# A change to a kernel

A Trainium2 kernel in Tile for eight cores. Each change is traced through the code before it is run; then its result is given, and at the end why.

## The inputs

From the reference program:

~~~python
kernel_name = 'mk_xattn_ffn_d2_seqx_r4_4dfbb6'
~~~

The reference program's inputs, by name, type and shape, before any split over the cores:

~~~text
x: bfloat16 [4, 512, 512]
ctx_2048: bfloat16 [4, 512, 512]
L0_xattn_Wi: bfloat16 [1536, 16]
L0_xattn_bi: bfloat16 [16]
L0_xattn_Wf: bfloat16 [1536, 16]
L0_xattn_bf: bfloat16 [16]
L0_xattn_ln_scale: bfloat16 [512]
L0_ffn_router_w: bfloat16 [16, 512]
L0_ffn_e_bias: bfloat16 [16]
L0_ffn_gate_up_proj: bfloat16 [16, 384, 512]
L0_ffn_down_proj: bfloat16 [16, 512, 192]
L0_ffn_shared_gate_w: bfloat16 [192, 512]
L0_ffn_shared_up_w: bfloat16 [192, 512]
L0_ffn_shared_down_w: bfloat16 [512, 192]
L1_ffn_w_gate: bfloat16 [2048, 512]
L1_ffn_w_up: bfloat16 [2048, 512]
L1_ffn_w_down: bfloat16 [512, 2048]
~~~

## The kernel

This version passes the check below.

~~~python
import math
import ml_dtypes
import numpy as np
from concourse import bass, mybir
from concourse.replica_groups import get_cc_xor_peer_info
BF = mybir.dt.bfloat16
F32 = mybir.dt.float32
FH = mybir.dt.float16
ACT = mybir.ActivationFunctionType
OP = mybir.AluOpType
AX = mybir.AxisListType
ALL8 = [list(range(8))]
BATCH = ("core_a", "core_b")
EIGHT = ("core_a", "core_b", "hbm")
BIG = 1.0e30
QS = 1.0 / math.sqrt(32.0)
LQS = math.log(QS)
def input_shard_spec():
    return {
        "x": (BATCH, None, None),
        "ctx_2048": (BATCH, None, None),
        "L0_ffn_gate_up_proj": (EIGHT, None, None),
        "L0_ffn_down_proj": (EIGHT, None, None),
        "L1_ffn_w_gate": (EIGHT, None),
        "L1_ffn_w_up": (EIGHT, None),
        "L1_ffn_w_down": (None, EIGHT),
    }
def kernel(tc, ins, outs):
    nc = tc.nc
    V, S, G, T, Y = nc.vector, nc.scalar, nc.gpsimd, nc.tensor, nc.sync
    out = outs[0]
    cst = np.zeros((128, 128 + 128 + 132 + 16 + 16), np.float32)
    cst[:, 0:128] = np.eye(128)
    t_i, s_i = np.meshgrid(np.arange(128), np.arange(128), indexing="ij")
    cst[:, 128:256] = np.where(t_i <= s_i, 0.0, -BIG)
    ctr = np.eye(128, dtype=np.float32)
    for j in range(4):
        cst[32 * j:32 * j + 32, 256 + 33 * j:256 + 33 * j + 33] = 1.0
        ctr[32 * j:32 * j + 32, 32 * j:32 * j + 32] -= 1.0 / 32
    for j in range(3):
        cst[32 * j:32 * j + 16, 388:404] = np.eye(16)
    cst[:, 404:420] = -cst[:, 388:404]
    cst_d = nc.inline_tensor(cst.astype(ml_dtypes.bfloat16), name="cst_bf")
    csh_d = nc.inline_tensor(np.concatenate([np.eye(128, dtype=np.float32), ctr], 1).astype(np.float16), name="cst_fh")
    id_d = nc.inline_tensor(np.eye(16, dtype=np.float32), name="id_f")
    flag_d = nc.inline_tensor(np.array([[-BIG] * 16, [0.0] * 16], np.float32), name="flag_f")
    import contextlib
    es = contextlib.ExitStack()
    with es:
        P = es.enter_context(tc.sbuf_pool(name="main", bufs=1))
        W2 = es.enter_context(tc.sbuf_pool(name="work", bufs=2))
        W3 = es.enter_context(tc.sbuf_pool(name="work3", bufs=3))
        PT = es.enter_context(tc.psum_pool(name="pt", bufs=2))
        PM = es.enter_context(tc.psum_pool(name="pm", bufs=4))
        PA = es.enter_context(tc.psum_pool(name="pa", bufs=1))
        l0 = contextlib.ExitStack()
        P0 = l0.enter_context(tc.sbuf_pool(name="l0", bufs=1))
        def ps_t(shape, dt=BF):
            return PT.tile(shape, dt, name="pst", tag="pst")
        def ps_m(shape):
            return PM.tile(shape, F32, name="psm", tag="psm")
        S.preload_act_table_set("natural_log_exp_and_others")
        h = Y.partition_id() % 2
        own = bass.ds(h * 256, 256)
        oth = bass.ds((1 - h) * 256, 256)
        xs = P.tile([128, 4, 512], BF, name="xs")
        cx = P.tile([128, 4, 512], BF, name="cx")
        cb = P.tile([128, 420], BF, name="cb")
        ch = P0.tile([128, 256], FH, name="ch")
        idf = P0.tile([16, 16], F32, name="idf")
        flag = P0.tile([16, 1], F32, name="flag")
        def rows2(t):
            return t.rearrange("(b p) e -> p b e", p=128)
        wn = P0.tile([128, 12, 2, 16], BF, name="wn")
        bif = P0.tile([48, 1], BF, name="bif")
        S.dma_start(out=ch[:], in_=csh_d[:])
        S.dma_start(out=wn[:, :, 0, :], in_=ins["L0_xattn_Wi"][:, :].rearrange("(k p) n -> p k n", p=128))
        S.dma_start(out=wn[:, :, 1, :], in_=ins["L0_xattn_Wf"][:, :].rearrange("(k p) n -> p k n", p=128))
        Y.dma_start(out=xs[:, 0:2, :], in_=rows2(ins["x"][0, oth, :]))
        Y.dma_start(out=xs[:, 2:4, :], in_=rows2(ins["x"][0, own, :]))
        Y.dma_start(out=cx[:, 0:2, :], in_=rows2(ins["ctx_2048"][0, oth, :]))
        Y.dma_start(out=cx[:, 2:4, :], in_=rows2(ins["ctx_2048"][0, own, :]))
        S.dma_start(out=cb[:], in_=cst_d[:])
        G.dma_start(out=bif[0:16, :], in_=ins["L0_xattn_bi"][:].rearrange("(n o) -> n o", o=1))
        G.dma_start(out=bif[32:48, :], in_=ins["L0_xattn_bf"][:].rearrange("(n o) -> n o", o=1))
        G.dma_start(out=idf[:], in_=id_d[:])
        Y.dma_start(out=flag[:], in_=flag_d[bass.ds(h, 1), :].rearrange("o e -> e o"))
        ident = cb[:, 0:128]
        maskneg = cb[:, 128:256]
        bdm = cb[:, 256:388]
        selp = cb[:, 388:404]
        seln = cb[:, 404:420]
        identh = ch[:, 0:128]
        ctr_h = ch[:, 128:256]
        gn = P.tile([128, 3, 2, 512], BF, name="gn")
        gu = ins["L0_ffn_gate_up_proj"]
        def gsl(e, lo, n):
            return gu[e, :, :].rearrange("(two i) h -> i two h", two=2)[lo:lo + n, :, :]
        Y.dma_start(out=gn[:, 0, :, :], in_=gsl(0, 0, 128))
        dn = P.tile([128, 4, 2, 192], BF, name="dn")
        for e in range(2):
            Y.dma_start(out=dn[:, :, e, :], in_=rows2(ins["L0_ffn_down_proj"][e, :, :]))
        Y.dma_start(out=gn[0:64, 1, :, :], in_=gsl(0, 128, 64))
        Y.dma_start(out=gn[64:128, 1, :, :], in_=gsl(1, 0, 64))
        Y.dma_start(out=gn[:, 2, :, :], in_=gsl(1, 64, 128))
        lns = P.tile([128, 512], BF, name="lns")
        Y.dma_start(out=lns[:], in_=ins["L0_xattn_ln_scale"][:].partition_broadcast(128))
        rw_n = P.tile([16, 512], BF, name="rw_n")
        Y.dma_start(out=rw_n[:], in_=ins["L0_ffn_router_w"][:, :])
        eb = P.tile([128, 16], BF, name="eb")
        Y.dma_start(out=eb[:], in_=ins["L0_ffn_e_bias"][:].partition_broadcast(128))
        sg_n = P.tile([128, 2, 2, 512], BF, name="sg_n")
        for i, nm in enumerate(("L0_ffn_shared_gate_w", "L0_ffn_shared_up_w")):
            Y.dma_start(out=sg_n[:, 0, i, :], in_=ins[nm][0:128, :])
            Y.dma_start(out=sg_n[0:64, 1, i, :], in_=ins[nm][128:192, :])
        sd_n = P.tile([128, 4, 192], BF, name="sd_n")
        Y.dma_start(out=sd_n[:], in_=rows2(ins["L0_ffn_shared_down_w"][:, :]))
        fg_n = P.tile([128, 2, 2, 512], BF, name="fg_n")
        Y.dma_start(out=fg_n[:, :, 0, :], in_=rows2(ins["L1_ffn_w_gate"][:, :]))
        Y.dma_start(out=fg_n[:, :, 1, :], in_=rows2(ins["L1_ffn_w_up"][:, :]))
        fd_n = P.tile([128, 4, 256], BF, name="fd_n")
        Y.dma_start(out=fd_n[:], in_=rows2(ins["L1_ffn_w_down"][:, :]))
        nhalf = P.tile([128, 1], F32, name="nhalf")
        G.memset(nhalf[:], -0.5)
        eps6 = P.tile([128, 1], F32, name="eps6")
        G.memset(eps6[:], 1e-6)
        one = P.tile([128, 1], FH, name="one")
        G.memset(one[:], 1.0)
        eps5 = P.tile([128, 1], F32, name="eps5")
        G.memset(eps5[:], 1e-5)
        AM3 = P0.tile([128, 2, 256], BF, name="AM3")
        G.memset(AM3[:], 0.0)
        wg = P0.tile([128, 8, 48], FH, name="wg")
        G.memset(wg[:], 0.0)
        vaug = P0.tile([128, 4, 16, 33], FH, name="vaug")
        G.memset(vaug[:, :, :, 32:33], 1.0)
        bff = P0.tile([48, 1], F32, name="bff")
        bff2 = P0.tile([16, 1], F32, name="bff2")
        G.tensor_copy(bff[0:16, :], bif[0:16, :])
        G.tensor_copy(bff[32:48, :], bif[32:48, :])
        G.tensor_add(bff2[:], bff[0:16, :], flag[:])
        for i in range(2):
            o = 32 * i
            G.tensor_add(wg[:, 4:8, o:o + 16], wn[:, 4:8, i, :], wn[:, 8:12, i, :])
        for i in range(2):
            o = 32 * i
            G.tensor_copy(wg[:, 0:4, o:o + 16], wn[:, 0:4, i, :])
        def ln_stats(src, eps=1e-5):
            st = W2.tile([128, 6], F32, name="st", bufs=4)
            mv = W2.tile([128, 2], F32, name="mv", bufs=4)
            V.bn_stats(st[:], src)
            V.bn_aggr(mv[:], st[:])
            rs = W2.tile([128, 1], F32, name="rs", bufs=4)
            V.tensor_scalar(mv[:, 1:2], mv[:, 1:2], eps, None, OP.add)
            G.tensor_tensor(rs[:], mv[:, 1:2], nhalf[:], OP.pow)
            return mv[:, 0:1], rs[:, 0:1]
        def ln_stats_act(src):
            st = W2.tile([128, 6], F32, name="st", bufs=4)
            mv = W2.tile([128, 2], F32, name="mv", bufs=4)
            V.bn_stats(st[:], src)
            V.bn_aggr(mv[:], st[:])
            rs = W2.tile([128, 1], F32, name="rs", bufs=4)
            S.activation(rs[:], mv[:, 1:2], ACT.Ln, bias=eps5[:, 0:1])
            S.activation(rs[:], rs[:], ACT.Exp, scale=-0.5)
            return mv[:, 0:1], rs[:, 0:1]
        xn = P0.tile([128, 4, 512], FH, name="xn")
        xnT = P0.tile([128, 4, 512], FH, name="xnT")
        cxT = P.tile([128, 4, 512], FH, name="cxT")
        def cp(eng, dst, src):
            (V.tensor_copy if eng is V else S.copy)(dst, src)
        def trp(src, dt=FH, pool=None, p=None):
            p = p or PM.tile([128, 4, 128], dt, name="psm", tag="psm") if pool else ps_t([128, 4, 128], dt)
            for k in range(4):
                T.transpose(p[:, k, :], src[:, k * 128:k * 128 + 128], identh if dt == FH else ident)
            return p
        def tr4(dst, src, dt=FH, ev=None):
            cp(ev, dst, trp(src, dt)[:])
        def hd(t):
            return t.rearrange("p (h d) -> p h d", d=32)
        def blk(t, b):
            return t[:, :, b * 128:b * 128 + 128]
        mst = {}
        def stats(b):
            st = W2.tile([128, 6], F32, name="st", bufs=4)
            mv = W2.tile([128, 2], F32, name="mv", bufs=4)
            V.bn_stats(st[:], xs[:, b, :])
            V.bn_aggr(mv[:], st[:])
            mst[b] = mv
        def rstd(b):
            rs = W2.tile([128, 1], F32, name="rs", bufs=4)
            S.activation(rs[:], mst[b][:, 1:2], ACT.Ln, bias=eps5[:, 0:1])
            S.activation(rs[:], rs[:], ACT.Exp, scale=-0.5)
            mst[b] = (mst[b], rs)
        def norm(b):
            mv, rs = mst[b]
            V.tensor_scalar(xn[:, b, :], xs[:, b, :], mv[:, 0:1], rs[:, 0:1], OP.subtract, OP.mult)
        gps = [ps_m([48, 256]) for _ in range(2)]
        def gates(hf):
            cs = slice(256 * hf, 256 * hf + 256)
            for n, k in enumerate((4, 5, 6, 7, 0, 1, 2, 3)):
                src = xnT if k < 4 else cxT
                T.matmul(gps[hf][:], lhsT=wg[:, k, :], rhs=src[:, k % 4, cs],
                         start=(n == 0), stop=(n == 7))
        la = P0.tile([48, 512], F32, name="la")
        lm = P0.tile([48, 512], F32, name="lm")
        Fc = P0.tile([16, 512], F32, name="Fc")
        av = P0.tile([16, 512], F32, name="av")
        Mx = P0.tile([16, 512], F32, name="Mx")
        def lsig(hf):
            cs = slice(256 * hf, 256 * hf + 256)
            S.activation(la[32:48, cs], gps[hf][32:48, :], ACT.Abs, bias=bff[32:48, :])
            S.activation(la[32:48, cs], la[32:48, cs], ACT.Exp, scale=-1.0)
            S.activation(la[32:48, cs], la[32:48, cs], ACT.Ln, bias=1.0)
        def minf(hf):
            cs = slice(256 * hf, 256 * hf + 256)
            V.tensor_scalar(lm[32:48, cs], gps[hf][32:48, :], bff[32:48, :], 0.0, OP.add, OP.min)
        def fcum(hf):
            cs = slice(256 * hf, 256 * hf + 256)
            V.tensor_tensor_scan(Fc[:, cs], lm[32:48, cs], la[32:48, cs], Fc[:, 255:256] if hf else 0.0,
                                 OP.add, OP.subtract)
        def avals(hf):
            cs = slice(256 * hf, 256 * hf + 256)
            V.scalar_tensor_tensor(av[:, cs], gps[hf][0:16, :], (bff[0:16, :] if hf else bff2[0:16, :]), Fc[:, cs],
                                   OP.add, OP.subtract)
        def mcum(hf):
            cs = slice(256 * hf, 256 * hf + 256)
            V.tensor_tensor_scan(Mx[:, cs], av[:, cs], av[:, cs], Mx[:, 255:256] if hf else -3.0e38,
                                 OP.max, OP.max)
        def center(b):
            vp = ps_t([128, 512], F32)
            for k in range(4):
                T.matmul(vp[:, k * 128:k * 128 + 128], lhsT=cxT[:, k, b * 128:b * 128 + 128], rhs=ctr_h,
                         start=True, stop=True)
            return vp
        def center_ev(b, vp, ev):
            cp(ev, vaug[:, b, :, 0:32], hd(vp[:]))
        def tr_g(gsrc, usrc, n=128, p=None):
            p = p or ps_t([128, 8, 128])
            for k in range(4):
                T.transpose(p[:, k, 0:n], gsrc[:, k * 128:k * 128 + 128], ident[0:n, 0:n])
            for k in range(4):
                T.transpose(p[:, 4 + k, 0:n], usrc[:, k * 128:k * 128 + 128], ident[0:n, 0:n])
            return p
        def tr_d(dsrc, n=128):
            p2 = ps_t([128, 4, 128])
            for k in range(4):
                T.transpose(p2[0:n, k, :], dsrc[:, k, :], ident)
            return p2
        def tr_unit(dst, gsrc, usrc, dsrc, n=128, ev=None):
            ev = ev or (S, V)
            p = tr_g(gsrc, usrc, n)
            cp(ev[0], dst[:, 0:8, 0:n], p[:, :, 0:n])
            p2 = tr_d(dsrc, n)
            cp(ev[1], dst[0:n, 8:12, :], p2[0:n, :, :])
        NU = 5
        wt = [W3.tile([128, 12, 128], BF, name=f"wt{u}", tag="wt") for u in range(NU)]
        wa = [P.tile([128, 8, 1536], BF, name=f"wa{u}") for u in range(3)]
        dflat = dn[:].rearrange("p b e i -> p b (e i)")
        def usrcs(u):
            if u < 3:
                return gn[:, u, 0, :], gn[:, u, 1, :], dflat[:, :, u * 128:u * 128 + 128]
            j = u - 3
            return fg_n[:, j, 0, :], fg_n[:, j, 1, :], fd_n[:, :, j * 128:j * 128 + 128]
        def bcast(cc, sem, u):
            inc = cc.remote_dma_broadcast_einops(
                wa[u][:], wt[u][:].rearrange("p a b -> p (a b)"), remote_sem=sem, repeat="R p f -> S p R f")
            cc.wait_inc(sem, inc, acquire=[wa[u][:]])
        def send(cc, sem, u, ev=None):
            g, up, d = usrcs(u)
            tr_unit(wt[u], g, up, d, ev=ev)
            bcast(cc, sem, u)
        nR = P0.tile([16, 2], F32, name="nR")
        qb = P0.tile([16, 2], F32, name="qb")
        E = P0.tile([16, 8, 128], F32, name="E")
        Ef = E[:].rearrange("n a b -> n (a b)")
        fm = P0.tile([16, 256], F32, name="fm")
        tmp = P0.tile([48, 2, 256], F32, name="tmp")
        ET = P0.tile([128, 8, 16], F32, name="ET")
        kw = P0.tile([128, 3, 16, 32], FH, name="kw")
        qs = P0.tile([128, 3, 16, 32], FH, name="qs")
        qsT = P0.tile([128, 3, 4, 128], FH, name="qsT")
        Sm = P0.tile([128, 2, 4, 132], FH, name="Sm")
        x1 = P.tile([128, 2, 512], F32, name="x1")
        CT = P0.tile([128, 2, 4, 4, 128], FH, name="CT")
        def et(lo, hi):
            etp = ps_t([128, hi - lo, 16], F32)
            for k in range(lo, hi):
                T.transpose(etp[:, k - lo, :], E[:, k, :], idf[:])
            return etp
        def et_ev(lo, hi, etp):
            V.tensor_copy(ET[:, lo:hi, :], etp[:])
        def eb3(k):
            return ET[:, k, :].unsqueeze(2).to_broadcast([128, 16, 32])
        def kscale(k, eng):
            eng.tensor_tensor(kw[:, k], hd(cx[:, k, :]), eb3(k), OP.mult)
        def qscale(j, eng):
            eng.tensor_tensor(qs[:, j], hd(xn[:, 2 + (j > 0), :]), eb3(3 + j), OP.mult)
        def qtr(j, ev):
            tr4(qsT[:, j], qs[:, j].rearrange("p h d -> p (h d)"), FH, ev)
        def state(j, ks):
            for hf in range(2):
                sps = ps_t([128, 2, 132], F32)
                for kk in range(2):
                    kb = 2 * hf + kk
                    for k in ks:
                        T.matmul(
                            sps[:, kk, :],
                            lhsT=kw[:, k, 4 * kb:4 * kb + 4, :].rearrange("p h d -> p (h d)"),
                            rhs=vaug[:, k, 4 * kb:4 * kb + 4, :].rearrange("p h d -> p (h d)"),
                            start=(k == ks[0]), stop=(k == ks[-1]))
                V.tensor_tensor(Sm[:, j, 2 * hf:2 * hf + 2, :], sps[:],
                                bdm.unsqueeze(1).to_broadcast([128, 2, 132]), OP.mult)
        def dexp(b, i):
            tk = slice(b * 128, b * 128 + 128)
            dps = ps_m([128, 4, 128])
            T.matmul(dps[:], lhsT=ident, rhs=maskneg.unsqueeze(1).to_broadcast([128, 4, 128]),
                     start=True, stop=False)
            T.matmul(dps[:], lhsT=AM3[:, 0, tk],
                     rhs=selp.rearrange("p (j i) -> p i j", i=4)[:, i, :].unsqueeze(2).to_broadcast([128, 4, 128]),
                     start=False, stop=False)
            for j in range(4):
                hh = 4 * j + i
                T.matmul(dps[:, j, :], lhsT=seln[:, hh:hh + 1].to_broadcast([128, 128]), rhs=AM3[:, 1, tk],
                         start=False, stop=(j == 3))
            return dps
        def dact(dps):
            Dt = W3.tile([128, 4, 128], FH, name="Dt")
            S.activation(Dt[:], dps[:], ACT.Exp)
            return Dt
        def qkmm(b, i):
            ok = slice(256 + b * 128, 256 + b * 128 + 128)
            qk = ps_m([128, 4, 128])
            rows = slice(32 * i, 32 * i + 32)
            for j in range(4):
                T.matmul(qk[:, j, :], lhsT=cxT[rows, j, ok], rhs=xnT[rows, j, ok], start=True, stop=True)
            return qk
        def cmul(b, i, qk, Dt):
            V.scalar_tensor_tensor(CT[:, b, i], qk[:], QS, Dt[:], OP.mult, OP.mult)
        def combine(b):
            hps = [PA.tile([128, 8, 33], F32, name=f"acc{hf}", tag=f"acc{hf}") for hf in range(2)]
            for kb in range(4):
                hq = hps[kb // 2][:, 4 * (kb % 2):4 * (kb % 2) + 4, :]
                T.matmul(hq, lhsT=qsT[:, b, kb, :], rhs=Sm[:, 0, kb, :], start=(kb % 2 == 0), stop=False)
                if b == 1:
                    T.matmul(hq, lhsT=qsT[:, 2, kb, :], rhs=Sm[:, 1, kb, :], start=False, stop=False)
            for i in range(4):
                for kb in range(4):
                    hh = 4 * kb + i
                    T.matmul(hps[hh // 8][:, hh % 8, :], lhsT=CT[:, b, i, kb, :], rhs=vaug[:, 2 + b, hh, :],
                             start=False, stop=(i == 3 and kb % 2 == 1))
            return hps
        dens = [W2.tile([128, 16], F32, name="den") for _ in range(2)]
        vars_ = [W2.tile([128, 16], F32, name="var") for _ in range(2)]
        sqs = [W2.tile([128, 16, 32], F32, name="sq", bufs=1)] * 2
        def fin_sq(b, hps):
            for hf in range(2):
                hs = slice(8 * hf, 8 * hf + 8)
                S.activation(sqs[b][:, hs, :], hps[hf][:, :, 0:32], ACT.Square)
                S.activation(dens[b][:, hs], hps[hf][:, :, 32], ACT.Abs)
        def fin_var(b):
            den, var = dens[b], vars_[b]
            for hf in range(2):
                hs = slice(8 * hf, 8 * hf + 8)
                V.tensor_reduce(var[:, hs], sqs[b][:, hs, :], AX.X, OP.add)
            V.scalar_tensor_tensor(den[:], den[:], 1e-6, ET[:, 6 + b, :], OP.add, OP.max)
            V.scalar_tensor_tensor(den[:], den[:], 1e-6, den[:], OP.mult, OP.mult)
            V.scalar_tensor_tensor(var[:], var[:], 1.0 / 32, den[:], OP.mult, OP.add)
        def fin_rs(b):
            var = vars_[b]
            S.activation(var[:], var[:], ACT.Ln)
            S.activation(var[:], var[:], ACT.Exp, scale=-0.5)
        def fin_x(b, hps, lo):
            for hf in (1, 0):
                hs = slice(8 * hf, 8 * hf + 8)
                V.tensor_tensor(hd(x1[:, b, :])[:, hs, :], hps[hf][:, :, 0:32],
                                vars_[b][:, hs].unsqueeze(2).to_broadcast([128, 8, 32]), OP.mult)
            for eng, c in ((G, slice(lo, 512)), (V, slice(0, lo))):
                if c.start < c.stop:
                    eng.tensor_tensor(x1[:, b, c], x1[:, b, c], lns[:, c], OP.mult)
                    eng.tensor_tensor(x1[:, b, c], x1[:, b, c], xs[:, 2 + b, c], OP.add)
        y1T = P.tile([128, 4, 256], BF, name="y1T")
        y1lT = P.tile([128, 4, 256], BF, name="y1lT")
        yls = [W2.tile([128, 512], BF, name="yl") for _ in range(2)]
        yhs = [W2.tile([128, 512], BF, name="yh") for _ in range(2)]
        ysc = {}
        def y_stats(b):
            ysc[b] = ln_stats_act(x1[:, b, :])
        def y_hi(b):
            V.tensor_scalar(yhs[b][:], x1[:, b, :], ysc[b][0], ysc[b][1], OP.subtract, OP.mult)
        yfs = {}
        def y_f(b, eng):
            yfs[b] = W2.tile([128, 512], F32, name="yf")
            eng.tensor_scalar(yfs[b][:], x1[:, b, :], ysc[b][0], ysc[b][1], OP.subtract, OP.mult)
        def y_lo(b, eng):
            eng.tensor_sub(yls[b][:], yfs[b][:], yhs[b][:])
        ws = P.tile([128, 2, 12, 128], BF, name="ws")
        rwT = P.tile([128, 4, 16], BF, name="rwT")
        ca = contextlib.ExitStack()
        cca = ca.enter_context(tc.collective(replica_groups=ALL8, shared_outs=[wa[u][:] for u in range(3)], sems=3))
        EN = mybir.EngineType
        ms = contextlib.ExitStack()
        ms.enter_context(tc.manual_schedule(engines={EN.PE, EN.Activation, EN.DVE}))
        fz = P0.tile([128, 512], BF, name="fz")
        V.memset(fz[:], 0.0)
        wup = PA.tile([128, 512], F32, name="acc0", tag="acc0")
        def fill(n, w=512):
            for _ in range(n):
                T.matmul(wup[:, 0:w], lhsT=fz[:, 0:128], rhs=fz[:, 0:w], start=True, stop=True)
        def fill2(n, w=512):
            wf = ps_t([128, 512], F32)
            for _ in range(n):
                T.matmul(wf[:, 0:w], lhsT=fz[:, 0:128], rhs=fz[:, 0:w], start=True, stop=True)
        def fill3(n, w=512):
            wf = ps_m([128, 512])
            for _ in range(n):
                T.matmul(wf[:, 0:w], lhsT=fz[:, 0:128], rhs=fz[:, 0:w], start=True, stop=True)
        fill(13)
        stats(0)
        stats(1)
        rstd(0)
        norm(0)
        rstd(1)
        p0 = trp(xn[:, 0, :], pool=PM)
        cp(S, blk(xnT, 0), p0[:])
        stats(2)
        norm(1)
        pc0 = trp(cx[:, 0, :], BF)
        pc1 = trp(cx[:, 1, :], BF)
        cp(S, blk(cxT, 0), pc0[:])
        fill(1)
        p1 = trp(xn[:, 1, :], pool=PM)
        pc2 = trp(cx[:, 2, :], BF)
        pc3 = trp(cx[:, 3, :], BF, p=PA.tile([128, 4, 128], BF, name="acc1", tag="acc1"))
        stats(3)
        rstd(2)
        rstd(3)
        norm(2)
        cp(S, blk(cxT, 1), pc1[:])
        norm(3)
        cp(V, blk(xnT, 1), p1[:])
        fill(1)
        p2 = trp(xn[:, 2, :], pool=PM)
        p3 = trp(xn[:, 3, :], pool=PM)
        cp(S, blk(cxT, 2), pc2[:])
        cp(V, blk(cxT, 3), pc3[:])
        cp(V, blk(xnT, 2), p2[:])
        cp(V, blk(xnT, 3), p3[:])
        gates(0)
        lsig(0)
        minf(0)
        gates(1)
        c0 = center(0)
        lsig(1)
        fcum(0)
        minf(1)
        avals(0)
        u0 = usrcs(0)
        pu0 = tr_g(u0[0], u0[1], p=PA.tile([128, 8, 128], BF, name="acc1", tag="acc1"))
        fill(4)
        center_ev(0, c0, S)
        c1 = center(1)
        fcum(1)
        mcum(0)
        avals(1)
        center_ev(1, c1, S)
        G.tensor_copy(AM3[0:16, 0, :], av[:, 256:512])
        G.tensor_sub(tmp[32:48, 0], av[:, 256:512], AM3[0:16, 0, :])
        G.tensor_copy(AM3[32:48, 0, :], tmp[32:48, 0])
        G.tensor_sub(AM3[64:80, 0, :], tmp[32:48, 0], AM3[32:48, 0, :])
        mcum(1)
        pd0 = tr_d(u0[2])
        fill(5)
        cp(S, wt[0][:, 8:12, :], pd0[:])
        V.tensor_copy(AM3[0:16, 1, :], Mx[:, 256:512])
        V.tensor_scalar(qb[:], Mx[:].rearrange("n (a b) -> n a b", b=128)[:, 1:3, 127], LQS, None, OP.add)
        V.tensor_sub(tmp[32:48, 1], Mx[:, 256:512], AM3[0:16, 1, :])
        V.tensor_scalar(nR[:], Mx[:].rearrange("n (a b) -> n a b", b=128)[:, 1:3, 127], -1.0, None, OP.mult)
        V.tensor_copy(AM3[32:48, 1, :], tmp[32:48, 1])
        S.activation(Ef[:, 384:640], Mx[:, 256:512], ACT.Exp, bias=qb[:, 0:1], scale=-1.0)
        V.tensor_sub(AM3[64:80, 1, :], tmp[32:48, 1], AM3[32:48, 1, :])
        S.activation(Ef[:, 0:256], av[:, 0:256], ACT.Exp, bias=nR[:, 0:1])
        S.activation(Ef[:, 256:384], av[:, 256:384], ACT.Exp, bias=nR[:, 1:2])
        S.activation(Ef[:, 640:768], Mx[:, 384:512], ACT.Exp, bias=qb[:, 1:2], scale=-1.0)
        qk = {}
        qk[0] = qkmm(0, 0)
        fill(2)
        d0 = dexp(0, 0)
        eq = et(0, 6)
        cp(V, wt[0][:, 0:8, :], pu0[:])
        bcast(cca, cca.sems[0], 0)
        et_ev(0, 6, eq)
        kscale(0, G)
        kscale(1, G)
        qscale(0, G)
        kscale(2, G)
        qscale(1, G)
        qscale(2, G)
        Dts = {0: dact(d0)}
        d1 = dexp(0, 1)
        qk[1] = qkmm(0, 1)
        cmul(0, 0, qk[0], Dts[0])
        V.tensor_add(fm[:], Fc[:, 256:512], Mx[:, 256:512])
        Dts[1] = dact(d1)
        d2 = dexp(0, 2)
        S.activation(Ef[:, 768:1024], fm[:], ACT.Exp, scale=-1.0)
        u1 = usrcs(1)
        pu1 = tr_g(u1[0], u1[1], p=PA.tile([128, 8, 128], BF, name="acc1", tag="acc1"))
        qk[2] = qkmm(0, 2)
        cmul(0, 1, qk[1], Dts[1])
        Dts[2] = dact(d2)
        c2 = center(2)
        cp(V, wt[1][:, 0:8, :], pu1[:])
        d3 = dexp(0, 3)
        qk[3] = qkmm(0, 3)
        cmul(0, 2, qk[2], Dts[2])
        center_ev(2, c2, S)
        Dts[3] = dact(d3)
        state(0, (0, 1))
        c3 = center(3)
        d0 = dexp(1, 0)
        qk[0] = qkmm(1, 0)
        cmul(0, 3, qk[3], Dts[3])
        center_ev(3, c3, S)
        qtr(0, S)
        Dts[0] = dact(d0)
        d1 = dexp(1, 1)
        en = et(6, 8)
        et_ev(6, 8, en)
        V.tensor_scalar(ET[:, 6:8, :], ET[:, 6:8, :], 1e-6, None, OP.add)
        h0 = combine(0)
        cmul(1, 0, qk[0], Dts[0])
        qk[1] = qkmm(1, 1)
        state(1, (2,))
        fin_sq(0, h0)
        Dts[1] = dact(d1)
        d2 = dexp(1, 2)
        cmul(1, 1, qk[1], Dts[1])
        fin_var(0)
        qk[2] = qkmm(1, 2)
        qtr(1, S)
        Dts[2] = dact(d2)
        d3 = dexp(1, 3)
        cmul(1, 2, qk[2], Dts[2])
        fin_rs(0)
        qk[3] = qkmm(1, 3)
        qtr(2, S)
        Dts[3] = dact(d3)
        fin_x(0, h0, 0)
        cmul(1, 3, qk[3], Dts[3])
        pd1 = tr_d(u1[2])
        cp(S, wt[1][:, 8:12, :], pd1[:])
        bcast(cca, cca.sems[1], 1)
        h1 = combine(1)
        fin_sq(1, h1)
        fin_var(1)
        fill3(3)
        y_stats(0)
        u2 = usrcs(2)
        pu2 = tr_g(u2[0], u2[1])
        fin_rs(1)
        fill3(2)
        pd2 = tr_d(u2[2])
        fin_x(1, h1, 352)
        y_hi(0)
        y_f(0, G)
        y_lo(0, G)
        cp(S, wt[2][:, 0:8, :], pu2[:])
        cp(S, wt[2][:, 8:12, :], pd2[:])
        bcast(cca, cca.sems[2], 2)
        ca.close()
        fill3(2)
        pws = tr_g(sg_n[:, 0, 0, :], sg_n[:, 0, 1, :])
        cp(S, ws[:, 0, 0:8, :], pws[:])
        fill3(2)
        pwd = tr_d(sd_n[:, :, 0:128])
        y_stats(1)
        y_hi(1)
        cp(S, ws[:, 0, 8:12, :], pwd[:])
        fill3(1)
        ty0 = trp(yhs[0][:], BF)
        cp(S, blk(y1T, 0), ty0[:])
        S.preload_act_table_set("silu_and_others")
        y_f(1, V)
        tr4(blk(y1T, 1), yhs[1][:], BF, V)
        y_lo(1, V)
        tr_unit(ws[:, 1], sg_n[0:64, 1, 0, :], sg_n[0:64, 1, 1, :], sd_n[:, :, 128:192], n=64, ev=(V, V))
        pr = ps_t([128, 4, 16])
        for k in range(4):
            T.transpose(pr[:, k, :], rw_n[:, k * 128:k * 128 + 128], ident[0:16, 0:16])
        V.tensor_copy(rwT[:], pr[:])
        ms.close()
        l0.close()
        P1 = es.enter_context(tc.sbuf_pool(name="late", bufs=1, reuse_waits="tile"))
        wa.append(P1.tile([128, 8, 1536], BF, name="wa3"))
        wa.append(wa[0])
        cw = P.tile([128, 2, 16], BF, name="cw")
        cw1 = P.tile([128, 2, 16, 64], BF, name="cw1")
        def route():
            lg = ps_m([128, 2, 16])
            for b in range(2):
                tr4(blk(y1lT, b), yls[b][:], BF, S)
                for q in range(2):
                    src = y1T if q == 0 else y1lT
                    for k in range(4):
                        T.matmul(lg[:, b, :], lhsT=src[:, k, b * 128:b * 128 + 128], rhs=rwT[:, k, :],
                                 start=(q == 0 and k == 0), stop=(q == 1 and k == 3))
            sc = W2.tile([128, 2, 16], F32, name="sc")
            S.activation(sc[:], lg[:], ACT.Tanh, scale=0.5)
            V.tensor_scalar(sc[:], sc[:], 0.5, 0.5, OP.mult, OP.add)
            sb = W2.tile([128, 2, 16], F32, name="sb")
            V.tensor_tensor(sb[:], sc[:], eb[:].unsqueeze(1).to_broadcast([128, 2, 16]), OP.add)
            t8 = W2.tile([128, 2, 8], F32, name="t8")
            wm = W2.tile([128, 2, 16], F32, name="wm")
            for b in range(2):
                V.max(t8[:, b, :], sb[:, b, :])
            for b in range(2):
                V.scalar_tensor_tensor(wm[:, b, :], sb[:, b, :], t8[:, b, 3:4], sc[:, b, :], OP.is_ge, OP.mult)
            sm = W2.tile([128, 2], F32, name="sm")
            V.tensor_reduce(sm[:], wm[:], AX.X, OP.add)
            V.tensor_scalar(sm[:], sm[:], 1e-20, None, OP.add)
            V.reciprocal(sm[:], sm[:])
            V.tensor_tensor(cw[:], wm[:], sm[:].unsqueeze(2).to_broadcast([128, 2, 16]), OP.mult)
            G.tensor_copy(cw1[:], cw[:].unsqueeze(3).to_broadcast([128, 2, 16, 64]))
        hst = P1.tile([128, 16, 256], BF, name="hst")
        Qp = P1.tile([128, 2, 512], BF, name="Qp")
        Qo = P1.tile([128, 2, 512], BF, name="Qo")
        x2 = P1.tile([128, 2, 512], F32, name="x2")
        x3 = P1.tile([128, 2, 512], F32, name="x3")
        th = P1.tile([128, 4, 512], BF, name="th")
        y3T = P1.tile([128, 4, 256], BF, name="y3T")
        yo = P1.tile([128, 2, 512], BF, name="yo")
        vs = P.tile([128, 2], F32, name="vs")
        ya = wa[1][:].rearrange("p r f -> p (r f)")[:, 0:8192]
        yav = [ya[:, lo:lo + 8 * n].rearrange("p (r e) -> p r e", r=8) for lo, n in ((0, 512), (4096, 256), (6144, 256))]
        BOTH = slice(0, 256)
        TS = (slice(0, 128), slice(128, 256))
        def gate_up(yT, wl, hT, c_of=None, n=128, ts=BOTH):
            w = ts.stop - ts.start
            gp = ps_m([128, 2, w])
            for g in range(2):
                for k in range(4):
                    T.matmul(gp[0:n, g, :], lhsT=wl(4 * g + k), rhs=yT[:, k, ts], start=(k == 0), stop=(k == 3))
            sl = W3.tile([128, w], BF, name="sl")
            S.activation(sl[0:n, :], gp[0:n, 0, :], ACT.Silu)
            if c_of is not None:
                cp = PT.tile([128, 256], F32, name="cpp", tag="pst")
                for b in range(2):
                    T.matmul(cp[:, b * 128:b * 128 + 128], lhsT=c_of(b), rhs=ident, start=True, stop=True)
                s2 = W3.tile([128, 256], BF, name="s2")
                V.tensor_tensor(s2[:], sl[:], cp[:], OP.mult)
                sl = s2
            V.tensor_tensor(hT[0:n, ts], sl[0:n, :], gp[0:n, 1, :], OP.mult)
        def down(acc, hT, b, wd, first, last, n=128):
            T.matmul(acc[:], lhsT=hT[0:n, b * 128:b * 128 + 128], rhs=wd, start=first, stop=last)
        def acc_pair():
            return [PA.tile([128, 512], F32, name=f"acc{b}", tag=f"acc{b}") for b in range(2)]
        acc = acc_pair()
        units = []
        for j, n in ((0, 128), (1, 64)):
            units.append((lambda k, j=j, n=n: ws[:, j, k, 0:n], None,
                          ws[0:n, j, 8:12, :].rearrange("p a b -> p (a b)"), n))
        for u in range(3):
            for r in range(8):
                def c_of(b, u=u, r=r):
                    if u == 1:
                        return cw1[:, b, 2 * r:2 * r + 2, :].rearrange("p e i -> p (e i)")
                    e = 2 * r + (1 if u == 2 else 0)
                    return cw[:, b, e:e + 1].to_broadcast([128, 128])
                units.append((lambda k, u=u, r=r: wa[u][:, r, k * 128:k * 128 + 128], c_of,
                              wa[u][:, r, 1024:1536], 128))
        cz = contextlib.ExitStack()
        def gather(u):
            with tc.collective(replica_groups=ALL8, shared_outs=[wa[u][:]], sems=1) as cc:
                send(cc, cc.sems[0], u, (V, V))
        NT = len(units)
        LAG = 10
        late = []
        def moe_down(idx):
            _, _, wd, n = units[idx]
            hT = hst[:, idx % 16, :]
            down(acc[0], hT, 0, wd, idx == 0, idx == NT - 1, n)
            if idx < NT - LAG:
                down(acc[1], hT, 1, wd, idx == 0, False, n)
            else:
                late.append((hT, wd, n))
        cc = None
        for idx, (wl, c_of, wd, n) in enumerate(units):
            if idx == 1:
                route()
            if idx == 3:
                gather(3)
            if idx == NT - 4:
                es2 = es.enter_context(tc.manual_schedule(engines={EN.PE, EN.Activation, EN.DVE}))
            gate_up(y1T, wl, hst[:, idx % 16, :], c_of, n)
            if idx:
                moe_down(idx - 1)
            if idx == 19:
                cc = cz.enter_context(tc.collective(replica_groups=ALL8, shared_outs=[wa[4][:], Qp[:], ya], sems=6))
                send(cc, cc.sems[0], 4, (V, V))
                vps = PT.tile([128, 2], F32, name="vps", tag="pst")
                for b in range(2):
                    for nb in range(4):
                        T.matmul(vps[:, b:b + 1], lhsT=cxT[:, nb, 256 + b * 128:256 + b * 128 + 128], rhs=one[:],
                                 start=(nb == 0), stop=(nb == 3))
                V.tensor_scalar(vs[:], vps[:], 0.5, None, OP.mult)
        zf = y1lT[:].rearrange("p a b -> p (a b)")
        def warm(n, dst, w=512):
            for _ in range(n):
                T.matmul(dst[:, 0:w], lhsT=zf[:, 0:128], rhs=zf[:, 0:w], start=True, stop=True)
        def x2q(t):
            V.tensor_tensor(x2[:, t, :], acc[t][:], x1[:, t, :], OP.add)
            m, r = ln_stats(x2[:, t, :])
            V.tensor_scalar(Qo[:, t, :], x2[:, t, :], m, r, OP.subtract, OP.mult)
        def x2v(t):
            V.tensor_scalar(x2[:, t, :], x2[:, t, :], vs[:, t:t + 1], None, OP.add)
        def qsend(t):
            for arm in tc.SwitchCoreId([EN.Pool], n=128):
                peer = get_cc_xor_peer_info(arm.logical, 1, node_id_4=arm.node_id_4)
                cc.remote_dma(Qp[:, t, :], Qo[:, t, :], remote_sem=cc.sems[1 + t], local_sem=None,
                              pid=peer.peer_pid, routing_id=peer.peer_routing_id,
                              dma_engine_mask=peer.peer_dma_mask)
            cc.wait_inc(cc.sems[1 + t], 16, acquire=[Qp[:, t, :]])
        moe_down(NT - 1)
        x2q(0)
        for i, (hT, wd, n) in enumerate(late):
            down(acc[1], hT, 1, wd, False, i == len(late) - 1, n)
        qsend(0)
        x2q(1)
        x2v(0)
        sps = [ps_m([128, 512]) for _ in range(4)]
        def score(nb, t, own, first, last):
            T.matmul(sps[nb][:], lhsT=(Qo if own else Qp)[:, t, nb * 128:nb * 128 + 128],
                     rhs=cx[:, (2 if own else 0) + t, :], start=first, stop=last)
        fw = ps_t([128, 512], F32)
        warm(2, fw)
        for nb in range(4):
            score(nb, 0, True, True, False)
        warm(4, fw)
        qsend(1)
        x2v(1)
        for nb in range(4):
            score(nb, 0, False, False, False)
        for nb in range(4):
            score(nb, 1, True, False, False)
        for nb in range(4):
            score(nb, 1, False, False, True)
            S.activation(th[:, nb, :], sps[nb][:], ACT.Tanh, scale=0.5 / math.sqrt(512.0))
        acc = acc_pair()
        for b in range(2):
            for nb in range(4):
                T.matmul(acc[b][:], lhsT=cxT[:, nb, 256 + b * 128:256 + b * 128 + 128], rhs=th[:, nb, :],
                         start=(nb == 0), stop=(nb == 3))
        fw = ps_m([128, 512])
        warm(8, fw)
        y3s = {}
        for b in range(2):
            V.scalar_tensor_tensor(x3[:, b, :], acc[b][:], 0.5, x2[:, b, :], OP.mult, OP.add)
            m, r = ln_stats(x3[:, b, :])
            y3s[b] = W2.tile([128, 512], BF, name="yh")
            V.tensor_scalar(y3s[b][:], x3[:, b, :], m, r, OP.subtract, OP.mult)
        def y3tr(b):
            p = trp(y3s[b][:], BF)
            for q in (slice(0, 2), slice(2, 4)):
                cp(S, y3T[:, q, TS[b]], p[:, q, :])
        def fw_l(u):
            return lambda k: wa[3 + u // 8][:, u % 8, k * 128:k * 128 + 128]
        def fdw(u, lo, hi):
            return wa[3 + u // 8][:, u % 8, 1024 + lo:1024 + hi]
        accF = acc_pair()
        accH = PM.tile([128, 256], F32, name="psm", tag="psm")
        def ffn_t0(u):
            down(accF[0], hst[:, u, :], 0, fdw(u, 0, 512), u == 0, u == 15)
        def ffn_t1(u, a, c):
            T.matmul(a, lhsT=hst[:, u, 128:256], rhs=fdw(u, c.start, c.stop), start=(u == 0), stop=(u == 15))
        PC = ((0, slice(0, 512)), (1, slice(0, 256)), (1, slice(256, 512)))
        accP = (accF[0][:], accF[1][:, 0:256], accH[:])
        def y_out(k):
            t, c = PC[k]
            V.tensor_tensor(yo[:, t, c], accP[k], x3[:, t, c], OP.add)
        y3tr(0)
        for u in range(16):
            gate_up(y3T, fw_l(u), hst[:, u, :], ts=TS[0])
            if u == 3:
                y3tr(1)
            if u > 1:
                ffn_t0(u - 2)
        for u in range(16):
            gate_up(y3T, fw_l(u), hst[:, u, :], ts=TS[1])
            if u < 2:
                ffn_t0(14 + u)
            else:
                ffn_t1(u - 2, accP[1], PC[1][1])
            if u == 2:
                y_out(0)
        ffn_t1(14, accP[1], PC[1][1])
        for u in range(2):
            ffn_t1(u, accP[2], PC[2][1])
        ffn_t1(15, accP[1], PC[1][1])
        for u in range(2, 16):
            ffn_t1(u, accP[2], PC[2][1])
        y_out(1)
        y_out(2)
        for arm in tc.SwitchCoreId([EN.Pool], n=128):
            me = arm.logical % 8
            for k, (t, c) in enumerate(PC):
                if me:
                    peer = get_cc_xor_peer_info(arm.logical, me, node_id_4=arm.node_id_4)
                    cc.remote_dma(yav[k][:, me], yo[:, t, c], remote_sem=cc.sems[3 + k], local_sem=None,
                                  pid=peer.peer_pid, routing_id=peer.peer_routing_id,
                                  dma_engine_mask=peer.peer_dma_mask)
                else:
                    n = sum(bin(get_cc_xor_peer_info(arm.logical + q, q, node_id_4=arm.node_id_4).peer_dma_mask).count("1")
                            for q in range(1, 8))
                    cc.wait_inc(cc.sems[3 + k], n, acquire=[yav[k]])
        orow = out.rearrange("b (h t p) e -> p (b h) t e", h=2, t=2)
        for arm in tc.SwitchCoreId([EN.SP], n=128):
            if arm.logical % 8 == 0:
                for k, (t, c) in enumerate(PC):
                    Y.dma_start(out=orow[:, 0, t, c], in_=yo[:, t, c])
                    Y.dma_start(out=orow[:, 1:8, t, c], in_=yav[k][:, 1:8])
        cz.close()
~~~

## The check

Each version is built for the chip and then run in the instruction-level simulator with its race detector on. The run must end, and the outputs must be finite and agree with the reference within bounds. A version can fail by a data race, a semaphore race, a deadlock, NaN or inf, wrong values, a read of memory that it has not written, or a refusal by the build. The simulator fills memory that was never written with NaN and refuses most reads of bytes that still belong to an earlier tile. Tile gives a tile its slot at its first write; tiles of one tag take their slots in the order in which the code first writes them, while other ready work may be reordered; a deadlock over slots is found when the kernel is built.

## Change 1, to the kernel above

~~~diff
--- before.py
+++ after.py
@@ -621,14 +621,17 @@
             V.reciprocal(sm[:], sm[:])
             V.tensor_tensor(cw[:], wm[:], sm[:].unsqueeze(2).to_broadcast([128, 2, 16]), OP.mult)
             G.tensor_copy(cw1[:], cw[:].unsqueeze(3).to_broadcast([128, 2, 16, 64]))
-        hst = P1.tile([128, 16, 256], BF, name="hst")
+        hst = P1.tile([128, 18, 256], BF, name="hst")
         Qp = P1.tile([128, 2, 512], BF, name="Qp")
         Qo = P1.tile([128, 2, 512], BF, name="Qo")
         x2 = P1.tile([128, 2, 512], F32, name="x2")
         x3 = P1.tile([128, 2, 512], F32, name="x3")
-        th = P1.tile([128, 4, 512], BF, name="th")
-        y3T = P1.tile([128, 4, 256], BF, name="y3T")
-        yo = P1.tile([128, 2, 512], BF, name="yo")
+        w2f = wa[2][:].rearrange("p r f -> p (r f)")
+        th = w2f[:, 0:2048].rearrange("p (n m) -> p n m", n=4)
+        xh = w2f[:, 2048:3072].rearrange("p (b e) -> p b e", b=2)
+        xl = w2f[:, 3072:4096].rearrange("p (b e) -> p b e", b=2)
+        y3T = y1T
+        yo = Qo
         vs = P.tile([128, 2], F32, name="vs")
         ya = wa[1][:].rearrange("p r f -> p (r f)")[:, 0:8192]
         yav = [ya[:, lo:lo + 8 * n].rearrange("p (r e) -> p r e", r=8) for lo, n in ((0, 512), (4096, 256), (6144, 256))]
@@ -673,14 +676,16 @@
             with tc.collective(replica_groups=ALL8, shared_outs=[wa[u][:]], sems=1) as cc:
                 send(cc, cc.sems[0], u, (V, V))
         NT = len(units)
-        LAG = 10
+        LAG = 11
         late = []
+        def slot(idx):
+            return hst[:, 16 + idx if idx < 2 else idx % 16, :]
         def moe_down(idx):
             _, _, wd, n = units[idx]
-            hT = hst[:, idx % 16, :]
+            hT = slot(idx)
             down(acc[0], hT, 0, wd, idx == 0, idx == NT - 1, n)
-            if idx < NT - LAG:
-                down(acc[1], hT, 1, wd, idx == 0, False, n)
+            if 2 <= idx < NT - LAG:
+                down(acc[1], hT, 1, wd, idx == 2, False, n)
             else:
                 late.append((hT, wd, n))
         cc = None
@@ -691,7 +696,7 @@
                 gather(3)
             if idx == NT - 4:
                 es2 = es.enter_context(tc.manual_schedule(engines={EN.PE, EN.Activation, EN.DVE}))
-            gate_up(y1T, wl, hst[:, idx % 16, :], c_of, n)
+            gate_up(y1T, wl, slot(idx), c_of, n)
             if idx:
                 moe_down(idx - 1)
             if idx == 19:
@@ -713,6 +718,9 @@
             V.tensor_scalar(Qo[:, t, :], x2[:, t, :], m, r, OP.subtract, OP.mult)
         def x2v(t):
             V.tensor_scalar(x2[:, t, :], x2[:, t, :], vs[:, t:t + 1], None, OP.add)
+        def x2s(t):
+            V.tensor_scalar(xh[:, t, :], x2[:, t, :], 2.0, None, OP.mult)
+            V.scalar_tensor_tensor(xl[:, t, :], x2[:, t, :], 2.0, xh[:, t, :], OP.mult, OP.subtract)
         def qsend(t):
             for arm in tc.SwitchCoreId([EN.Pool], n=128):
                 peer = get_cc_xor_peer_info(arm.logical, 1, node_id_4=arm.node_id_4)
@@ -720,13 +728,17 @@
                               pid=peer.peer_pid, routing_id=peer.peer_routing_id,
                               dma_engine_mask=peer.peer_dma_mask)
             cc.wait_inc(cc.sems[1 + t], 16, acquire=[Qp[:, t, :]])
+        NL = 4
+        for hT, wd, n in late[:NL]:
+            down(acc[1], hT, 1, wd, False, False, n)
         moe_down(NT - 1)
         x2q(0)
-        for i, (hT, wd, n) in enumerate(late):
-            down(acc[1], hT, 1, wd, False, i == len(late) - 1, n)
+        for i, (hT, wd, n) in enumerate(late[NL:]):
+            down(acc[1], hT, 1, wd, False, i == len(late) - NL - 1, n)
         qsend(0)
         x2q(1)
         x2v(0)
+        x2s(0)
         sps = [ps_m([128, 512]) for _ in range(4)]
         def score(nb, t, own, first, last):
             T.matmul(sps[nb][:], lhsT=(Qo if own else Qp)[:, t, nb * 128:nb * 128 + 128],
@@ -738,26 +750,30 @@
         warm(4, fw)
         qsend(1)
         x2v(1)
+        x2s(1)
         for nb in range(4):
             score(nb, 0, False, False, False)
         for nb in range(4):
             score(nb, 1, True, False, False)
+        acc = acc_pair()
+        for b in range(2):
+            for n, src in enumerate((xh, xl)):
+                T.matmul(acc[b][:], lhsT=ident, rhs=src[:, b, :], start=(n == 0), stop=False)
         for nb in range(4):
             score(nb, 1, False, False, True)
             S.activation(th[:, nb, :], sps[nb][:], ACT.Tanh, scale=0.5 / math.sqrt(512.0))
-        acc = acc_pair()
         for b in range(2):
             for nb in range(4):
                 T.matmul(acc[b][:], lhsT=cxT[:, nb, 256 + b * 128:256 + b * 128 + 128], rhs=th[:, nb, :],
-                         start=(nb == 0), stop=(nb == 3))
+                         start=False, stop=(nb == 3))
         fw = ps_m([128, 512])
         warm(8, fw)
         y3s = {}
         for b in range(2):
-            V.scalar_tensor_tensor(x3[:, b, :], acc[b][:], 0.5, x2[:, b, :], OP.mult, OP.add)
-            m, r = ln_stats(x3[:, b, :])
+            m, r = ln_stats(acc[b][:], 4e-5)
             y3s[b] = W2.tile([128, 512], BF, name="yh")
-            V.tensor_scalar(y3s[b][:], x3[:, b, :], m, r, OP.subtract, OP.mult)
+            V.tensor_scalar(y3s[b][:], acc[b][:], m, r, OP.subtract, OP.mult)
+            S.mul(x3[:, b, :], acc[b][:], 0.5)
         def y3tr(b):
             p = trp(y3s[b][:], BF)
             for q in (slice(0, 2), slice(2, 4)):
~~~

### Trace

1. The diff, hunk by hunk.
 - Tiles: `hst` goes from 16 to 18 slots of 256 bf16. `th`, `xh` and `xl` become views of `wa[2]`, `y3T` becomes `y1T`, and `yo` becomes `Qo`.
 - `LAG` goes from 10 to 11. `slot(idx)` sends units 0 and 1 to slots 16 and 17. `acc[1]` takes direct downs for units 2 up to NT-LAG, with start at unit 2.
 - `gate_up` writes `slot(idx)`.
 - `x2s(t)` is new: a bf16 high part and low part of 2·x2.
 - The late downs are split 4 / rest around `moe_down(NT - 1)`.
 - `x2s(0)` and `x2s(1)` are called. `acc_pair()` moves ahead of the last scores, and identity matmuls seed it.
 - `x3` and the norm come from `acc[b]` in PSUM, with eps 4e-5 and `S.mul`.

2. Counts. NT = 2 + 24 = 26 and NT - LAG = 15. Direct units for `acc[1]` are 2 to 14. Units 0, 1 and 15 to 25 are late, 13 in all. After the loop `moe_down(24)` has run, so `late` holds 12 entries, and `late[:4]` is units 0, 1, 15, 16. `moe_down(25)` appends the thirteenth. `late[4:]` has nine entries and its stop falls at i == 13 - 4 - 1 = 8, the last. Start is at unit 2, whose output covers all 128 partitions and 512 columns. Each unit is added exactly once.

3. Can a late unit's activations be overwritten before use? Units 16 to 25 write slots 0 to 9, whose previous users, units 2 to 9, had their direct downs long before. Unit 15 keeps slot 15, and units 0 and 1 keep 16 and 17, which no other unit uses. Unit 1 reads `hT[0:64]` against 64 rows of `ws`. The FFN writes slots 0 to 15 only after these reads. Closed by `16 + idx if idx < 2 else idx % 16`.

4. Can a late unit's weights be overwritten? The collective at idx 19 shares `wa[4]` (= `wa[0]`) and `ya`, the first 8192 elements of `wa[1]`. Late units 0 and 1 read `ws`, and none reads `wa[0]`. Newly late is unit 15, u = 1 and r = 5, whose down weights lie at 5·1536 + 1024 = 8704 to 9215, beyond 8192. Units 16 and 17 lie higher still. Closed by `[:, 0:8192]`.

5. The views of `wa[2]`. `th` is 0:2048, `xh` 2048:3072 and `xl` 3072:4096, covering r = 0, r = 1 and the first 1024 elements of r = 2. Readers are units 18, 19 and 20, among them the late downs at 1024:1536 and 2560:3072. All those downs are written before `x2s(0)`, so Tile orders the vector writes behind the PE reads. Does a remote write still arrive there? The only one is `bcast(cca, cca.sems[2], 2)`, and its `cc.wait_inc(sem, inc, acquire=[wa[u][:]])` precedes the MoE reads. `wa[2]` is not in the later `shared_outs`. The three views are disjoint and each is written before its matmul.

6. `y3T = y1T`: both are [128, 4, 256] bf16. The last MoE `gate_up` precedes `y3tr(0)`, and the warm matmuls read `y1lT`, not `y1T`. These are local engine accesses, which Tile orders.

7. New arithmetic. `x2v(t)` runs before `x2s(t)`, so `vs` is included. The bank receives xh + xl + cxT·th ≈ 2·x2 + sum, which is 2·x3 under the former formula. Its variance is four times that of x3, so eps 4e-5 matches 1e-5. `S.mul(..., 0.5)` gives x3. The high/low split keeps about 16 bits. Values agree.

8. Operands and banks. `ident` is bf16 in the main pool and pairs with bf16 `xh`/`xl`. `bn_stats` and `tensor_scalar` take one PSUM tensor input each, which the Trainium skill's PSUM page allows for VectorE. The `S.mul` read of `acc[b]` shares a bank with vector reads, and reads collide too on that page, but Tile serialises any same-bank pair of two engines. The seed group starts once per bank with full width, and the attention matmuls follow with `start=False`.

9. Slots. The moved `acc_pair()` first writes after `x2q(1)` has read the old `acc[1]`. The seeds need `x2s(1)`, a vector instruction earlier in the written order that waits on no later matmul. `accF` waits for `S.mul` and the normalisation, both written before it. No cycle. Space falls: 1 KiB is added to `hst`, and 4 + 2 + 2 KiB go.

10. `yo = Qo`: shapes agree, both [128, 2, 512] bf16. Readers of `Qo` are the own-score matmuls, which Tile orders on PE, and the send in `qsend`: `cc.remote_dma(Qp[:, t, :], Qo[:, t, :], remote_sem=cc.sems[1 + t], local_sem=None, ...)`. The later writer is `V.tensor_tensor(yo[:, t, c], accP[k], x3[:, t, c], OP.add)`. What tells the sender that its outgoing DMA has finished reading `Qo`? The completion increment lands on the peer's semaphore, and the local semaphore is declined. Formerly `Qo` was never rewritten, so nothing had to answer that.

11. Could the following `cc.wait_inc(cc.sems[1 + t], 16, acquire=[Qp[:, t, :]])` answer it? On core A it counts increments coming from core B = A^1, an independent transfer. For t = 0 a chain might exist: if the wait holds B's Pool queue, B's send of t = 1 follows the arrival of A's t = 0, and A consumes that send before `y_out(0)`.

12. For t = 1 no such chain appears. After B receives A's t = 1 half, the next thing B sends to A is its final `yo`. A's `y_out(1)` and `y_out(2)` do not wait for that. They wait on A's matmuls and x3, which depend on B's `Qo` halves, sent without regard to A's second send. The long FFN in between is time, not an order. The Trainium skill's DMA page gives completion semaphores as the ordering available to a kernel, and this send's goes only to the peer. So the read of `Qo[:, 1, :]` by the remote DMA and the vector writes of `yo[:, 1, :]` are unordered on the printed lines.

13. The final sends and `Y.dma_start` read `yo` after `y_out` by ordinary dependencies. `yav` lies in `wa[1]`, as before. Nothing further there.

14. Weighing. Slots, weights, the `wa[2]` views, values and banks all close. One fault remains: `Qo` is rewritten as `yo` with no local evidence that the outgoing exchange has been read. Data would probably be right in time, but a race detector goes by ordering. Whether the builder adds a hidden wait for a send with `local_sem=None` is not shown. The forecast is a data race on `Qo`, the t = 1 half most clearly.

Verdict before the run: it fails with a data race (chance of passing: 38 in 100).

### Result

The version passed the check.

## Why change 1 passed

A near version failed with a data race:

~~~text
concourse.bass_interp.WorkerRaceCondition: Worker process crashed during simulation: 1 (exit code 1)
Worker 1 raised bass_rust.RaceCondition: Multi-core race on wa1_203: prior op issued by core 0, current op issued by core 5 (detected on core 0)
WRITE(wa1_203) without proper synchronization with prior op READ(wa1_203) which is core 0 PE instruction #1352, but this WRITE is only synchronized with core 0 PE instructions through #1202.
[cut]
~~~

From that version to this one:

~~~diff
--- before.py
+++ after.py
@@ -622,5 +622,5 @@
             V.tensor_tensor(cw[:], wm[:], sm[:].unsqueeze(2).to_broadcast([128, 2, 16]), OP.mult)
             G.tensor_copy(cw1[:], cw[:].unsqueeze(3).to_broadcast([128, 2, 16, 64]))
-        hst = P1.tile([128, 16, 256], BF, name="hst")
+        hst = P1.tile([128, 18, 256], BF, name="hst")
         Qp = P1.tile([128, 2, 512], BF, name="Qp")
         Qo = P1.tile([128, 2, 512], BF, name="Qo")
@@ -677,12 +677,14 @@
                 send(cc, cc.sems[0], u, (V, V))
         NT = len(units)
-        LAG = 13
+        LAG = 11
         late = []
+        def slot(idx):
+            return hst[:, 16 + idx if idx < 2 else idx % 16, :]
         def moe_down(idx):
             _, _, wd, n = units[idx]
-            hT = hst[:, idx % 16, :]
+            hT = slot(idx)
             down(acc[0], hT, 0, wd, idx == 0, idx == NT - 1, n)
-            if idx < NT - LAG:
-                down(acc[1], hT, 1, wd, idx == 0, False, n)
+            if 2 <= idx < NT - LAG:
+                down(acc[1], hT, 1, wd, idx == 2, False, n)
             else:
                 late.append((hT, wd, n))
@@ -695,5 +697,5 @@
             if idx == NT - 4:
                 es2 = es.enter_context(tc.manual_schedule(engines={EN.PE, EN.Activation, EN.DVE}))
-            gate_up(y1T, wl, hst[:, idx % 16, :], c_of, n)
+            gate_up(y1T, wl, slot(idx), c_of, n)
             if idx:
                 moe_down(idx - 1)
~~~

Passing hinges on which late downs still read `wa[1]` after the collective opened at idx 19 offers `ya`, elements 0 to 8191, to peers. That collective can order a peer's write behind accesses made before it opens; it does not cover a read issued later. The rule is read from the message: the WRITE was synchronized only through #1202, while the READ was #1352.

With `LAG = 13`, units 13 and 14 were late. Their down weights start at 3·1536 + 1024 = 5632 and 4·1536 + 1024 = 7168, both inside `ya`. Core 5 writes core 0 through `yav[k][:, me]` with me = 5; for k = 2 that is 7424 to 7679, inside unit 14's 7168 to 7679. Core 5's other two ranges, 2560 to 3071 and 5376 to 5631, meet no late down's read, so the pair is unit 14's late down and the final send.

`LAG = 11` makes unit 15 the first late unit of `wa[1]`, at 8704, past 8192. Units 0 and 1 replace 13 and 14 in `late` and read `ws`. Their activations survive because `slot` puts them in 16 and 17, where units 16 and 17 do not write.

`Qo` reused as `yo` raised no report; that Tile tracks the send's read of `Qo` is likely, since the run passed, but the mechanism is not printed.

On a chip. No chip run of this version is shown, and a pass in the simulator leaves that open.

The trace in hindsight. Step 12 went wrong: "The read of `Qo[:, 1, :]` by the remote DMA and the vector writes of `yo[:, 1, :]` are unordered". It took `local_sem=None` to mean that nothing local follows the read, without checking. `Qo[:, t, :]` is a source operand of a Tile instruction, and Tile derives write-after-read waits from access history. The passing kernel also rewrites a sent buffer: five `wt` tiles share three slots, so `wt[3]` reuses a slot that `bcast` sent from with no local semaphore named. That was a hint rather than proof, since a broadcast may also deliver to its sender.

Step 11's condition for a chain at t = 0 does not hold: here `cc.wait_inc` itself holds no engine; it gates later accesses to `Qp[:, t, :]`. The t = 0 half therefore has no better chain than t = 1. Step 12 also says that the next thing B sends to A is its final `yo`; the final sends all go to the core whose `arm.logical % 8` is 0, so that holds only when A is that core.

Step 4 was right and closed the risk that the near version met; its numbers recount correctly. Step 14 carried step 12's error into its verdict: the one fault it left open was no fault to the detector.

To carry over. When work is deferred past the opening of a collective, compute the element range of each deferred read and compare it with every range in `shared_outs`. Before calling a sent buffer's local reuse a race, check whether the send, with `local_sem=None` as here, names it as a tracked operand.
